# A change to a kernel

A Trainium2 kernel in raw Bass. Each change is traced through the code before it is run; then its result is given, and at the end why.

## The inputs

From the reference program:

~~~python
kernel_name = 'mk_metaformer_d2_conv_nhwc384_r4_b9c3c1'
~~~

The reference program's inputs, by name, type and shape:

~~~text
x: float32 [16, 32, 32, 96]
L0_conv_Wc: float32 [96, 96]
L0_conv_bc: float32 [96]
L0_conv_Wo: float32 [96, 96]
L0_conv_bo: float32 [96]
L0_conv_W1h: float32 [2, 96]
L0_conv_b1h: float32 [2]
L0_conv_W2h: float32 [1024, 8]
L0_conv_b2h: float32 [1024]
L0_conv_W1w: float32 [2, 96]
L0_conv_b1w: float32 [2]
L0_conv_W2w: float32 [1024, 8]
L0_conv_b2w: float32 [1024]
L0_ffn_gate_w: float32 [96, 4]
L0_ffn_gate_b: float32 [4]
L0_ffn_w1: float32 [4, 96, 384]
L0_ffn_b1: float32 [4, 384]
L0_ffn_w2: float32 [4, 384, 96]
L0_ffn_b2: float32 [4, 96]
L1_conv_W_in: float32 [96, 428]
L1_conv_W_conv: float32 [3, 3, 1, 224]
L1_conv_b_conv: float32 [224]
L1_conv_dt_bias: float32 [12]
L1_conv_A_log: float32 [12]
L1_conv_D_param: float32 [12]
L1_conv_gamma: float32 [192]
L1_conv_beta: float32 [192]
L1_conv_W_out: float32 [192, 96]
L1_ffn_gate_w: float32 [96, 4]
L1_ffn_gate_b: float32 [4]
L1_ffn_w1: float32 [4, 96, 384]
L1_ffn_b1: float32 [4, 384]
L1_ffn_w2: float32 [4, 384, 96]
L1_ffn_b2: float32 [4, 96]
~~~

## The kernel

This version passes the check below. Parts that the changes do not touch are left out, as marked.

~~~python
from contextlib import ExitStack
import concourse.bass as bass
from concourse import mybir
ALU = mybir.AluOpType
ACT = mybir.ActivationFunctionType
AX = mybir.AxisListType
F32 = mybir.dt.float32
F32R = mybir.dt.float32r
P = 128
IMG, SIDE, D = 16, 32, 96
PACK = P // SIDE
G = IMG // PACK
Q = 4
NQ = SIDE // Q
NT = G * NQ
BANK = 512
# ... lines 17 to 19 left out
NEXP, HID = 4, 384
NC = NEXP * HID // P
CPE = HID // P
INNER, NH, HD, NS = 192, 12, 16, 16
CONV = INNER + 2 * NS
XB = CONV + NS
TAPS = 9
CENTRE = TAPS // 2
# ... lines 28 to 33 left out
SLOTS = 2
CONVD = CONV + NH
PARTS = [0, 2 * SLOTS * Q * P, 3 * SLOTS * Q * P]
# ... lines 37 to 39 left out
SPLIT = max(SPLITS[-1], PARTS[-1])
# ... lines 41 to 54 left out
class Chain:
    def __init__(self, eng, sem):
        self.eng, self.sem, self.base, self.n = eng, sem, 0, 0
    def done(self, ins):
        ins.then_inc(self.sem, 1)
        self.n += 1
    def wait(self):
        self.eng.wait_ge(self.sem, self.base + self.n)
    def link(self, ins):
        self.done(ins)
        self.wait()
# ... lines 66 to 71 left out
def metaformer(nc, inp, out, stop=9):
    with ExitStack() as ctx:
        def sb(name, shape, dt=F32):
# ... lines 75 to 77 left out
        ps = ctx.enter_context(nc.psum_tensor("ps", [P, 8, BANK], F32))
        xr = sb("residual", [P, G, SIDE, D])
# ... lines 80 to 83 left out
        whole = consts[:, 3 * P:4 * P]
        tri = consts[:, 4 * P:4 * P + SIDE]
        lower = consts[:, 4 * P + SIDE:CONSTS].rearrange("p (a b) -> p a b", b=NEXP)
# ... lines 87 to 94 left out
        b2 = sb("b2", [D, NEXP])
        gw = sb("gw", [D + 1, NEXP])
        xn = sb("xn", [P, SIDE, D])
        rounded = sb("rounded", [P, 2, SPLIT], F32R)
        w1r, w2r, xtr, hidr, gwr = (rounded[:, :, a:b] for a, b in zip(SPLITS[:-1], SPLITS[1:]))
        w2r = w2r.rearrange("p s (c d) -> p s c d", d=D)
        hidr = hidr.rearrange("p s (r n) -> p s r n", r=RING)
        xtr = xtr.rearrange("p s (t n) -> p s t n", t=2)
        x3, rest, wtap, wrest, wright, wz = (rounded[:, :, a:b] for a, b in zip(PARTS[:-1], PARTS[1:]))
        x3 = x3.rearrange("p s (n k t) -> p s n k t", n=2, k=SLOTS)
        rest = rest[:, 0, :].rearrange("p (k t) -> p k t", k=SLOTS)
        wtap = wtap.rearrange("p s (n y c) -> p s n y c", n=2, y=ROWS3)
        wrest = wrest[:, 0, :].rearrange("p (y c) -> p y c", y=ROWS3)
# ... lines 108 to 114 stand in the diff
                n *= s
            ap = arena[:, top[0]:top[0] + n]
            top[0] += n
            assert top[0] <= ARENA, top[0]
            names = "abcd"[:len(shape)]
# ... lines 120 to 126 stand in the diff
        rhs0 = part(NV)
        w2z = part(2, SIDE * SIDE)
        xt0 = part(2 * BANK)
        vc = part(SIDE, NV)
        vh = part(SIDE, D)
        oh = part(SIDE, D)
        yb = part(2, 2 * SIDE)
        ywt = part(2 * SIDE)
        yt = part(2, P)
        row_max = part(SIDE)
        row_sum = part(SIDE)
        row_inv = part(SIDE)
# ... lines 139 to 145 stand in the diff
        gd = part(Q, NEXP)
        gth = part(Q, NEXP)
        gn = part(Q, NEXP)
        ge = part(Q, NEXP)
        gmask = part(Q, NEXP)
        gcmp = part(Q, NEXP, NEXP)
# ... lines 152 to 195 stand in the diff
        ones_set, prep_pe, prep_done = sem("ones_set"), sem("prep_pe"), sem("prep_done")
        stage_end, waited = sem("stage_end"), sem("waited")
        var_ready, rstd_ready = sem("var_ready"), sem("rstd_ready")
        m_ln, m_b01_pe, m_b01_ev = sem("m_ln"), sem("m_b01_pe"), sem("m_b01_ev")
        m_v_pe, m_v_ev, m_yb, m_yt_pe, m_yt_ev = (sem(n) for n in ("m_v_pe", "m_v_ev", "m_yb", "m_yt_pe", "m_yt_ev"))
        m_z_pe, m_sub, m_exp, m_at, m_w_pe, m_w_add = (sem(n) for n in ("m_z_pe", "m_sub", "m_exp", "m_at", "m_w_pe", "m_w_add"))
        ffn_sems = []
        for l in range(2):
            ffn_sems.append({n: sem(f"f{l}_{n}") for n in (
# ... lines 205 to 211 stand in the diff
        def experts_due(t, c, lag):
            first, last = (isinstance(t, int) and t == n for n in (0, NT - 1))
            for before in (0, 1):
                e, n = divmod(c - lag + NC * before, CPE)
                if n == CPE - 1 and 0 <= e < NEXP and not (before and (first or c >= NC)):
                    yield before, e
        def layer_norm(dve, ch, src, dst, n, width, which_eps, count, ready, part=None, own=None):
            if part != 1:
                row_stats(dve, ch, src, n, width, which_eps, own or token_norm)
            if part == 0:
                return
            _, mom, _, has_rstd = own or token_norm
            dve.wait_ge(has_rstd, count)
            mo = mom[:, :, 0:n]
            for r in range(n):
                i = dve.tensor_scalar(dst(r), src(r), mo[:, 0, r:r + 1], mo[:, 5, r:r + 1], ALU.subtract, ALU.mult)
# ... lines 228 to 230 left out
        y_norm = (stats_y, moments_y, s["var_y"], s["rstd_y"])
        def row_stats(dve, ch, src, n, width, which_eps, own):
            sums, mom, has_var, _ = own
            for r in range(n):
                i = dve.bn_stats(sums[:, r, :], src(r))
                ch.done(i)
            ch.wait()
            sv = sums[:, 0:n, :]
            mo = mom[:, :, 0:n]
            ch.done(dve.tensor_tensor(mo[:, 0, :], sv[:, :, 1], sv[:, :, 4], ALU.add))
            ch.done(dve.tensor_tensor(mo[:, 1, :], sv[:, :, 1], sv[:, :, 4], ALU.subtract))
# ... lines 242 to 245 left out
            dve.tensor_scalar(mo[:, 4, :], mo[:, 3, :], 1.0 / width, which_eps, ALU.mult, ALU.add).then_inc(has_var, 1)
        def rstd(pool, n, count, own=None):
# ... lines 248 to 250 left out
        LN_FFN0 = G
# ... lines 252 to 268 left out
        def quad(g, r, lag):
            i = row(g, r, lag)
            return None if i is None or i % Q else i // Q
        T_AHEAD, U_LAG = 3, 11
        BETWEEN = (T_AHEAD + U_LAG) // Q + 1
        def before_t(g, k):
            return g * (3 * NQ) + (k + 2 * (max(0, k - (BETWEEN - 1)) if isinstance(g, int) else k - (BETWEEN - 1)))
        def before_u(g, c):
            return g * (3 * NQ) + (2 * c + (min(c + BETWEEN, NT) if isinstance(g, int) else c + BETWEEN))
        @block.sync
        def _(sp_):
            sp_.dma_start(consts[:, :], inp["consts"]).then_inc(const_in, 16)
            for g in range(G):
                if g:
                    sp_.wait_ge(x_in, 64 * g)
                for b in range(PACK):
                    sp_.dma_start(xr[b * SIDE:(b + 1) * SIDE, g, :, :],
                                  inp["x"][g * PACK + b].rearrange("h w d -> w h d")).then_inc(x_in, 16)
                if g == 0:
                    sp_.dma_start(wc[0:D, 0:D], inp["Wc"]).then_inc(mix_in, 16)
                    sp_.dma_start(wc[0:D, D:D + 1], inp["bc"]).then_inc(mix_in, 16)
                    sp_.dma_start(wo_t[0:D, :], inp["WoT"]).then_inc(mix_in, 16)
                    sp_.dma_start(bo[D:D + 1, :], inp["bo"]).then_inc(mix_in, 16)
                    sp_.dma_start(rhs0[0:D + 1, 2 * D:NV], inp["W1T"]).then_inc(mix_in, 16)
                    sp_.wait_ge(ones_set, 1)
                    for m in range(2):
                        for c in range(SEG):
                            sp_.dma_start(w2z[8 * c:8 * c + 8, m, c * P:(c + 1) * P], inp["W2T"][m, c]).then_inc(mix_in, 16)
                        sp_.dma_start(w2z[64:65, m, :], inp["b2z"][m]).then_inc(mix_in, 16)
            def ffn_weights(l):
                w = inp["ffn"][l]
                sp_.dma_start(w1[0:D, :].rearrange("p (e h) -> p e h", h=HID), w["w1"].rearrange("e d h -> d e h")).then_inc(ffn_in, 16)
                sp_.dma_start(w1[D:D + 1, :], w["b1"]).then_inc(ffn_in, 16)
                sp_.dma_start(w2[:, :, :], w["w2"].rearrange("e (c p) d -> p (e c) d", p=P)).then_inc(ffn_in, 16)
                sp_.dma_start(b2[:, :], w["b2T"]).then_inc(ffn_in, 16)
                sp_.dma_start(gw[0:D, :], w["gate_w"]).then_inc(ffn_in, 16)
# ... lines 305 to 311 stand in the diff
                    sp_.dma_start(wtap0[D + n:D + n + 1, CENTRE, CONV:CONV + NH], inp["dt_bias"]).then_inc(ssm_in, 16)
                sp_.dma_start(winx[0:D, :], inp["Win_x"]).then_inc(ssm_in, 16)
                for n in range(2):
                    sp_.dma_start(wtap0[D + n:D + n + 1, CENTRE, 0:CONV], inp["b_conv"]).then_inc(ssm_in, 16)
                sp_.dma_start(wcv[0:D, :, :], inp["W_conv"].partition_broadcast(D)).then_inc(ssm_in, 16)
                sp_.dma_start(a_log, inp["A_log"].partition_broadcast(P)).then_inc(ssm_in, 16)
                sp_.dma_start(d_par, inp["D_param"].partition_broadcast(P)).then_inc(ssm_in, 16)
                sp_.dma_start(gamma[0:D, :], inp["gamma"]).then_inc(ssm_in, 16)
# ... lines 320 to 332 stand in the diff
            ch = Chain(pool, pool_chain)
            def ffn(f, ln_before):
                def tile(t, par=None):
                    par = t % 2 if par is None else par
                    last = isinstance(t, int) and t == NT - 1
                    for n, c in enumerate(POOL_CHUNKS):
                        pool.wait_ge(f["gelu"], t * NC + (c + 1))
                        r = c % RING
# ... lines 341 to 346 stand in the diff
            ch.link(pool.memset(yt[:, :, :], 1.0))
            pool.memset(w2z[:, :, :], 0.0).then_inc(ones_set, 1)
            with pool.Fori(0, G) as g:
                rstd(pool, SIDE, g + 1)
            if stop >= 2:
# ... lines 352 to 361 stand in the diff
                    need(pool, s["d_pe"], g * SIDE + (Q * c + i + 1 - Q))
# ... lines 363 to 368 stand in the diff
                def decayed(g, i):
                    pool.wait_ge(s["state"], g * SIDE + (i + 1))
                    if i % Q == 0:
                        pool.wait_ge(s["ex"], g * NQ + (i // Q + 1))
                    pool.tensor_tensor(st1[:, :, :], st[:, :, :],
                                       ex3[:, i // Q % 2, 2, i % Q, :].unsqueeze(2).to_broadcast([P, NH, HD]), ALU.mult).then_inc(s["s1"], 1)
                def step(g, r):
# ... lines 376 to 381 stand in the diff
                        steps_from(g, c, 1)
                        pool.wait_ge(s["w"], g * NQ + (c + 1))
                        scaled(c, xw, wdt[:, :, :], "xw")
                        scaled(c, xd, d_par.unsqueeze(1).to_broadcast([P, Q, NH]), "xd")
                    if (c := quad(g, r, 6)) is not None:
                        steps_from(g, c, 2)
                    if (c := quad(g, r, 7)) is not None:
                        steps_from(g, c, 3)
                    if (c := quad(g, r, 9)) is not None:
                        rstd(pool, Q, g * NQ + (c + 1), y_norm)
                    if (k := quad(g, r, -6)) is not None:
                        rstd(pool, Q, g * NQ + (LN_MIX1 + k + 1))
                steps_of_rows(pool, step)
            if stop >= 4:
                ffn(ffn_sems[1], LN_FFN1)
        @block.scalar
        def _(act):
            act.sem_inc(m_b01_ev, 2)
            with act.Fori(0, G) as g:
                def evacuate(k, dst):
                    act.wait_ge(m_b01_pe, g * (2 * NQ) + (k + 1))
                    act.copy(dst, bank(k % 2)[0:dst.shape[0], 0:dst.shape[1]]).then_inc(m_b01_ev, 1)
                evacuate(0, xt0[0:D, 0:BANK])
                for r in range(SIDE // 2):
                    q = r // 2 + 1
                    if r % 2 == 0 and q < NQ:
                        evacuate(q, xt0[0:D, q % 2 * BANK:(q % 2 + 1) * BANK])
# ... lines 409 to 438 left out
            if stop >= 2:
                act.wait_ge(stage_end, 1)
                act.wait_ge(ffn_in, 16 * 6)
                ffn(ffn_sems[0])
            if stop >= 3:
                act.wait_ge(ssm_in, 16 * 13)
                act.activation(a_exp, a_log, ACT.Exp).then_inc(act_chain, 1)
                act.sem_inc(s["b0_ev"], 1)
                act.wait_ge(prep_done, 2)
                def spread(g, k):
                    act.wait_ge(s["b0_pe"], before_t(g, k) + 1)
                    act.copy(x3[0:D, 0, 0, k % SLOTS, :], bank(0)[0:D, :]).then_inc(s["hi"], 1)
                def moved(dst, src, side):
                    dst, src = (a.rearrange("p s (a w) -> p s a w", w=SIDE) for a in (dst, src))
# ... lines 453 to 459 left out
                def shift_rest(g, k):
                    here = x3[:, :, 0, k % SLOTS, :]
                    moved(x3[third[3], :, 1, k % SLOTS, :], here[third[1]], 1)
                    for n, half in enumerate((0, 1, 0)):
                        ins = moved(rest[third[n], k % SLOTS, :].unsqueeze(1), here[third[2], half:half + 1], 1)
                    ins.then_inc(s["x3"], 1)
                def conv_tanh(g, i):
                    act.wait_ge(s["cv"], g * SIDE + (i + 1))
                    need(act, s["cv_ev"], g * SIDE + i)
                    act.activation(th[:, 0:CONV], bank(1 + i % 2)[:, 0:CONV], ACT.Tanh).then_inc(s["cv_th"], 1)
                def decays(g, c):
                    act.wait_ge(s["cs"], g * NQ + (c + 1))
                    act.activation(ex3[:, c % 2, :, :, :].rearrange("p a b c -> p (a b c)"), bank(7)[:, 0:3 * Q * NH], ACT.Exp).then_inc(s["ex"], 1)
                def pair_decay(g, i):
                    act.wait_ge(s["d_pe"], g * SIDE + (i + 1))
                    act.activation(ll[:, i % 2, :, :].rearrange("p a b -> p (a b)"), bank(4)[:, 0:NH * SIDE], ACT.Exp).then_inc(s["l"], 1)
                def z_tanh(g, q, n):
                    act.wait_ge(s["z_pe"], g * (2 * NQ) + (2 * q + n + 1))
                    need(act, s["z_ev"], g * (2 * NQ) + (2 * q + n))
                    act.activation(thz[0:D, :], bank(3)[0:D, :], ACT.Tanh).then_inc(s["z_th"], 1)
# ... lines 480 to 482 left out
                def step(g, r):
                    if (i := row(g, r, 0)) is not None:
                        conv_tanh(g, i)
                    if (k := quad(g, r, 1 - T_AHEAD)) is not None:
                        shift_rest(g, k)
                    if (c := quad(g, r, 5)) is not None:
                        decays(g, c)
                    if (c := quad(g, r, U_LAG)) is not None:
                        affine(g, c, 0)
                    if (q := quad(g, r, 4)) is not None:
                        z_tanh(g, q, 0)
                    if (q := quad(g, r, 5)) is not None:
                        z_tanh(g, q, 1)
                    if (c := quad(g, r, U_LAG)) is not None:
                        affine(g, c, 1)
                    if (k := quad(g, r, -T_AHEAD)) is not None:
                        spread(g, k)
                    if (i := row(g, r, 5)) is not None:
                        pair_decay(g, i)
                    if (k := quad(g, r, -T_AHEAD)) is not None:
                        shift_most(g, k)
                    if (q := quad(g, r, 3)) is not None:
# ... lines 505 to 507 left out
            if stop >= 4:
                act.wait_ge(stage_end, 3)
                act.wait_ge(ffn_in, 16 * 12)
                ffn(ffn_sems[1])
        @block.tensor
        def _(pe):
# ... lines 514 to 522 stand in the diff
                def bank01(k):
                    pe.wait_ge(m_b01_ev, g * (2 * NQ) + (k + 1))
                def to_columns(q):
                    pe.wait_ge(m_ln, g * NQ + (q + 1))
                    bank01(q)
                    for i in range(Q):
                        ins = pe.transpose(bank(q % 2)[0:D, i * P:(i + 1) * P], xn[:, Q * q + i, :], ident)
                    ins.then_inc(m_b01_pe, 1)
                to_columns(0)
                pe.wait_ge(m_w_add, g * NQ + NQ)
                for r in range(SIDE // 2):
# ... lines 534 to 536 left out
                            to_columns(q + 1)
                        pe.wait_ge(m_b01_ev, g * (2 * NQ) + (2 + q + 1))
                    if r >= 2:
                        pe.wait_ge(m_v_ev, g * (SIDE // 2) + (r - 1))
                    for i in range(2):
                        h = 2 * r + i
# ... lines 543 to 549 stand in the diff
                pe.wait_ge(m_yt_ev, g + 1)
                for m in range(2):
                    for n in range(2):
                        ins = pe.matmul(bank(6 - 2 * m + n), yt[0:65, m, :], w2z[0:65, m, n * BANK:(n + 1) * BANK], start=True, stop=True)
                    ins.then_inc(m_z_pe, 1)
                for m in range(2):
                    pe.wait_ge(m_at, g * 2 + (m + 1))
                    for q in range(NQ):
                        if m == 0:
# ... lines 559 to 565 stand in the diff
                                pb = slice(b * SIDE, (b + 1) * SIDE)
                                val = vh[pb, w, :] if m == 0 else vc[pb, w, 0:D]
                                ins = pe.matmul(bank(2 * m + q % 2)[pb, i * D:(i + 1) * D], at[pb, m, :, w], val, start=True, stop=True)
                        ins.then_inc(m_b01_pe if m == 0 else m_w_pe, 1)
            def product(dst, left, right, start=True, stop=True):
                pe.matmul(dst, left[0], right[0], start=start, stop=False)
                pe.matmul(dst, left[1], right[0], start=False, stop=False)
                return pe.matmul(dst, left[0], right[1], start=False, stop=stop)
            def halves(a):
                return a[:, 0], a[:, 1]
            def ffn(f):
                def x_in_columns(t):
                    pe.wait_ge(f["ln"], t + 1)
                    need(pe, f["xt"], t)
                    for i in range(Q):
                        ins = pe.transpose(bank(4)[0:D, i * P:(i + 1) * P], xn4[:, i, :], ident)
                    ins.then_inc(f["xt_pe"], 1)
                def y_in_rows(t, e):
                    pe.wait_ge(f["y_ev"], t * NEXP + (e + 1))
                    need(pe, f["comb"], t * NEXP + (e - 1))
                    for i in range(Q):
                        ins = pe.transpose(bank(6 + e % 2)[:, i * D:(i + 1) * D], yte[0:D, e % 2, i * P:(i + 1) * P], ident[0:D, 0:D])
                    ins.then_inc(f["yt_pe"], 1)
# ... lines 589 to 598 left out
                def tile(t, par=None):
# ... lines 600 to 604 left out
                    for c in range(2 * NC if last else NC):
                        if c < NC:
                            up(t, par, c)
                        if c == 0:
                            for i in range(Q):
                                ins = product(bank(5)[:, i * NEXP:(i + 1) * NEXP], halves(xtr[0:D + 1, :, par, i * P:(i + 1) * P]), halves(gwr[0:D + 1, :, :]))
                            ins.then_inc(f["gate_pe"], 1)
# ... lines 612 to 620 left out
            if stop >= 2:
                pe.wait_ge(stage_end, 1)
                ffn(ffn_sems[0])
            if stop >= 3:
                pe.wait_ge(prep_done, 2)
                def to_columns(g, k):
                    pe.wait_ge(s["ln"], g * NQ + (k + 1))
                    pe.wait_ge(s["b0_ev"], before_t(g, k) + 1)
                    for i in range(Q):
                        ins = pe.transpose(bank(0)[0:D, i * P:(i + 1) * P], xn[:, k % 2 * Q + i, :], ident)
                    ins.then_inc(s["b0_pe"], 1)
                def conv(g, i):
# ... lines 633 to 639 left out
                    dst = bank(1 + i % 2)
                    for y in rows:
                        slot = (h + y) // Q % SLOTS
                        tokens = slice((h + y) % Q * P, ((h + y) % Q + 1) * P)
                        c = CONV if y else CONVD
                        for n in range(2):
                            for x_part, w_part in ((0, 0), (0, 1), (1, 0)):
                                pe.matmul(dst[:, 0:c], x3[:, x_part, n, slot, tokens], wtap[:, w_part, n, y + 1, 0:c],
                                          start=(y == 0 and n == x_part == w_part == 0), stop=False)
                        k = D if y else D + 2
                        ins = pe.matmul(dst[:, 0:c], rest[0:k, slot, tokens], wrest[0:k, y + 1, 0:c], start=False, stop=(y == rows[-1]))
                    ins.then_inc(s["cv"], 1)
                def z_columns(g, q, n):
                    need(pe, s["z_ev"], g * (2 * NQ) + (2 * q + n))
                    if n == 0:
                        need(pe, s["o_add"], g * NQ + (q - 2))
                    product(bank(3)[0:D, :], halves(wz[0:D, :, n, :]), halves(x3[0:D, :, 0, q % SLOTS, :])).then_inc(s["z_pe"], 1)
                def sums(g, c):
                    pe.wait_ge(s["a"], g * NQ + (c + 1))
                    a = av[:, c % 2, :, :].rearrange("p a b -> p (a b)")
                    for n, w in enumerate((upto, later, whole)):
                        ins = pe.matmul(bank(7)[:, n * Q * NH:(n + 1) * Q * NH], w, a, start=True, stop=True)
                    ins.then_inc(s["cs"], 1)
                def pairs(g, i):
# ... lines 664 to 674 stand in the diff
                    c, j = i // Q, i % Q
                    if j == 0:
                        pe.wait_ge(s["xdt"], g * NQ + (c + 1))
# ... lines 678 to 687 stand in the diff
                            ins = pe.matmul(bank(5)[pb, n * HD:(n + 1) * HD], mm[pb, i % 2, n, :], xdt[pb, c % 2, j, n, :], start=True, stop=True)
# ... lines 689 to 699 stand in the diff
                    for i in range(Q):
                        ins = pe.transpose(bank(0)[0:D, i * P:(i + 1) * P], u4[:, i, n * D:(n + 1) * D], ident)
                    ins.then_inc(s["b0_pe"], 1)
                def project(g, c):
                    pe.wait_ge(s["gate"], g * NQ + (c + 1))
                    last = 2 * (c + 3)
                    pe.wait_ge(s["z_ev"], g * (2 * NQ) + (min(last, 2 * NT) if isinstance(g, int) else last))
                    for i in range(Q):
                        for n in range(2):
                            ins = pe.matmul(bank(3)[:, i * D:(i + 1) * D], g4[0:D, n, i * P:(i + 1) * P], wout[0:D, n, :], start=(n == 0), stop=(n == 1))
                    ins.then_inc(s["o_pe"], 1)
                def step(g, r):
                    if (i := row(g, r, 0)) is not None:
                        conv(g, i)
                    if (c := quad(g, r, U_LAG)) is not None:
                        u_columns(g, c, 0)
                    if (q := quad(g, r, 4)) is not None:
                        z_columns(g, q, 0)
                    if (q := quad(g, r, 5)) is not None:
                        z_columns(g, q, 1)
                    if (k := quad(g, r, -T_AHEAD)) is not None:
# ... lines 721 to 723 left out
                    if (c := quad(g, r, 5)) is not None:
                        sums(g, c)
                    if (c := quad(g, r, U_LAG)) is not None:
                        u_columns(g, c, 1)
                    if (c := quad(g, r, 14)) is not None:
# ... lines 729 to 732 left out
            if stop >= 4:
                pe.wait_ge(stage_end, 3)
                ffn(ffn_sems[1])
            pe.wait_ge(waited, held[0])
        def split(dve, ch, src, dst):
            ch.link(dve.tensor_copy(dst[:, 0], src))
            return dve.tensor_tensor(dst[:, 1], src, dst[:, 0].bitcast(F32), ALU.subtract)
        def mixer1(dve, ch):
# ... lines 741 to 751 stand in the diff
            for n in range(2):
                ch.done(split(dve, ch, by_row[:, :, 1 - n, 0:CONV], wtap[0:D, :, n, :, 0:CONV]))
            ch.done(split(dve, ch, by_row[:, 1, 1, CONV:CONVD], wtap[0:D, :, 0, 1, CONV:CONVD]))
            ch.link(split(dve, ch, by_row[:, :, 2, 0:CONV], wright[0:D]))
            third = [slice(n * SIDE, (n + 1) * SIDE) for n in range(4)]
            for n in range(2):
                ch.done(dve.tensor_copy(wtap[third[3], :, n, :, 0:CONV], wright[third[n]].bitcast(F32)))
            for n, half in enumerate((0, 0, 1)):
                ch.done(dve.tensor_copy(wrest[third[n], :, 0:CONV], wright[third[2], half].bitcast(F32)))
            bias, parts, picked = wtap0[D:D + 2, CENTRE, :], wrest[D:D + 2, 1, :], wtap0[D:D + 2, 0, :]
            ch.link(dve.tensor_copy(parts, bias))
            ch.link(dve.tensor_tensor(picked, bias, parts.bitcast(F32), ALU.subtract))
            ch.link(dve.tensor_scalar(picked, picked, ident[D:D + 2, D + 1:D + 2], None, ALU.mult))
            ch.link(dve.scalar_tensor_tensor(parts, parts.bitcast(F32), ident[D:D + 2, D:D + 1], picked, ALU.mult, ALU.add))
            dve.sem_inc(prep_done, 1)
            dve.memset(st[:, :, :], 0.0).then_inc(s["state"], 1)
            def conv_silu(g, i):
                b = bank(1 + i % 2)
                dve.wait_ge(s["cv_th"], g * SIDE + (i + 1))
                ch.done(dve.tensor_copy(dtr[:, i // Q % 2, i % Q, :], b[:, CONV:CONV + NH]))
                dve.scalar_tensor_tensor(xbc[:, i // Q % 2, i % Q, 0:CONV], th[:, 0:CONV], 1.0, b[:, 0:CONV], ALU.add, ALU.mult).then_inc(s["cv_ev"], 1)
            def weigh(g, c):
                dve.wait_ge(s["ex"], g * NQ + (c + 1))
                dve.tensor_tensor(wdt[:, :, :], dt[:, c % 2, :, :], ex3[:, c % 2, 1, :, :], ALU.mult).then_inc(s["w"], 1)
            def attend(g, i):
                dve.wait_ge(s["l"], g * SIDE + (i + 1))
                ch.link(dve.tensor_tensor(gmk, bank(4)[:, NH * SIDE:NH * SIDE + SIDE], tri, ALU.mult))
                dve.tensor_tensor(mm[:, i % 2, :, :], ll[:, i % 2, :, :], gmk.unsqueeze(1).to_broadcast([P, NH, SIDE]), ALU.mult).then_inc(s["m"], 1)
            def gather(g, i):
                c, j = i // Q, i % Q
                y = yy[:, c % 2, j, :].rearrange("p (h e) -> p h e", e=HD)
                heads = bank(5)[:, 0:2 * INNER].rearrange("p (a h e) -> p a h e", a=2, e=HD)
                dve.wait_ge(s["y_pe"], g * SIDE + (i + 1))
                ch.link(dve.tensor_tensor(y, heads[:, 1], ex3[:, c % 2, 0, j, :].unsqueeze(2).to_broadcast([P, NH, HD]), ALU.mult))
                dve.tensor_tensor(y, y, heads[:, 0], ALU.add).then_inc(s["y"], 1)
                dve.wait_ge(s["s1"], g * SIDE + (i + 1))
                dve.wait_ge(s["ds_pe"], g * SIDE + (i + 1))
                if i % SIDE == SIDE - 1:
                    dve.memset(st[:, :, :], 0.0).then_inc(s["state"], 1)
                else:
                    dve.tensor_tensor(st[:, :, :], st1[:, :, :], bank(6)[:, 0:INNER].rearrange("p (h e) -> p h e", e=HD), ALU.add).then_inc(s["state"], 1)
                if j == 0:
                    dve.wait_ge(s["xd"], g * NQ + (c + 1))
                dve.wait_ge(s["y"], g * SIDE + (i + 1))
                ch.done(dve.tensor_tensor(y, y, xd[:, c % 2, j, :, :], ALU.add))
            flat = lambda a: a.rearrange("p a b -> p (a b)")
            def time_steps_begin(g, q):
                x = flat(dtr[:, q % 2, :, :])
                ch.wait()
# ... lines 801 to 807 stand in the diff
                u, r, r2, p = sp[:, 1, :], sp[:, 2, :], sp[:, 3, :], sp[:, 4, :]
                ch.link(dve.tensor_scalar(r, u, 2.0, None, ALU.add))
                ch.link(dve.reciprocal(r, r))
                ch.link(dve.tensor_tensor(r, r, u, ALU.mult))
                ch.link(dve.tensor_tensor(r2, r, r, ALU.mult))
                ch.link(dve.tensor_scalar(p, r2, 1.0 / 15, None, ALU.mult))
                for k in (13, 11, 9, 7, 5, 3):
                    ch.link(dve.scalar_tensor_tensor(p, p, 1.0 / k, r2, ALU.add, ALU.mult))
                ch.link(dve.scalar_tensor_tensor(p, p, 1.0, r, ALU.add, ALU.mult))
                ch.link(dve.scalar_tensor_tensor(flat(dt[:, q % 2, :, :]), p, 2.0, sp[:, 5, :], ALU.mult, ALU.add))
                dve.tensor_tensor(av[:, q % 2, :, :], dt[:, q % 2, :, :], neg_a.unsqueeze(1).to_broadcast([P, Q, NH]), ALU.mult).then_inc(s["a"], 1)
# ... lines 819 to 821 left out
            def z_silu(g, q, n):
                dve.wait_ge(s["z_th"], g * (2 * NQ) + (2 * q + n + 1))
                need(dve, s["gate"], g * NQ + (q - 1))
                dve.scalar_tensor_tensor(szt[0:D, q % 2, n, :], thz[0:D, :], 1.0, bank(3)[0:D, :], ALU.add, ALU.mult).then_inc(s["z_ev"], 1)
            def gate(g, c):
                dve.wait_ge(s["b0_ev"], before_u(g, c) + 3)
                dve.wait_ge(s["z_ev"], g * (2 * NQ) + (2 * c + 2))
                ch.done(dve.tensor_tensor(g4[0:D, 0, :], g4[0:D, 0, :], szt[0:D, c % 2, 0, :], ALU.mult))
                dve.tensor_tensor(g4[0:D, 1, :], g4[0:D, 1, :], szt[0:D, c % 2, 1, :], ALU.mult).then_inc(s["gate"], 1)
# ... lines 831 to 833 left out
            def add_output(g, c):
                dve.wait_ge(s["o_pe"], g * NQ + (c + 1))
                rows = quad_rows(g, c)
                dve.tensor_tensor(rows, rows, bank(3)[:, 0:Q * D].rearrange("p (a b) -> p a b", b=D), ALU.add).then_inc(s["o_add"], 1)
            def norm_y(g, c, part):
                if part == 0:
                    ch.wait()
                layer_norm(dve, ch, lambda n: yy[:, c % 2, n, :], lambda n: u4[:, n, :], Q, INNER, 1e-5, g * NQ + (c + 1), s["u"], part, y_norm)
            def norm_x(g, k, part):
                layer_norm(dve, ch, lambda n: quad_rows(g, k)[:, n, :], lambda n: xn[:, k % 2 * Q + n, :], Q, D, 1e-6, g * NQ + (LN_MIX1 + k + 1), s["ln"], part)
            def step(g, r):
                ch.wait()
                if (c := quad(g, r, 12)) is not None:
                    gate(g, c)
                if (i := row(g, r, 0)) is not None:
                    conv_silu(g, i)
                if (c := quad(g, r, 10)) is not None:
                    norm_y(g, c, 1)
                if (k := quad(g, r, -5)) is not None:
                    norm_x(g, k, 1)
                if (c := quad(g, r, 5)) is not None:
# ... lines 855 to 862 stand in the diff
                    z_silu(g, q, 1)
                if (k := quad(g, r, -T_AHEAD)) is not None:
                    low(g, k)
                if (c := quad(g, r, 14)) is not None:
# ... lines 867 to 872 stand in the diff
                    norm_x(g, k, 0)
                if (q := quad(g, r, 3)) is not None:
                    time_steps_begin(g, q)
            steps_of_rows(dve, step, lambda g: ch.enter(g, SSMC), lambda: ch.leave(G - 1, SSMC))
            dve.wait_ge(s["o_add"], G * NQ)
        @block.vector
        def _(dve):
            ch = Chain(dve, dve_chain)
            ch.done(dve.memset(xt0[D:D + 1, :], 1.0))
            ch.done(dve.memset(rhs0[D:D + 1, 0:D], 0.0))
            dve.wait_ge(mix_in, 16 * 23)
            ch.done(dve.tensor_copy(rhs0[0:D, 0:D], wo_t[0:D, :]))
            dve.wait_ge(prep_pe, 1)
            ch.done(dve.tensor_copy(rhs0[0:D, D:2 * D], bank(5)[0:D, 0:D]))
            ch.wait()
            dve.tensor_tensor(rhs0[D:D + 1, D:2 * D], bank(5)[D:D + 1, 0:D], bo[D:D + 1, :], ALU.add).then_inc(prep_done, 1)
            dve.sem_inc(m_w_add, NQ)
            def normalise(g):
                dve.wait_ge(x_in, g * 64 + 64)
                layer_norm(dve, ch, lambda r: xr[:, g, r, :], lambda r: xn[:, r, :], SIDE, D, 1e-6, g + 1, m_ln)
            def group(g):
                dve.wait_ge(m_v_ev, g * (SIDE // 2) + SIDE // 2)
                ch.done(dve.tensor_copy(yb[:, 0, :].rearrange("p (e h) -> p e h", e=2), vc[:, :, 2 * D:2 * D + 2].rearrange("p h e -> p e h")))
                ch.link(dve.tensor_copy(yb[:, 1, :].rearrange("p (e h) -> p e h", e=2), vc[:, :, 2 * D + 2:NV].rearrange("p h e -> p e h")))
                dve.transpose(ywt, yb[:, 1, :]).then_inc(m_yb, 1)
                ch.done(dve.transpose(vh[:, :, :].rearrange("p w d -> p d w"), vc[:, :, 0:D].rearrange("p h d -> p d h")))
                ch.done(dve.tensor_tensor(xr[:, g, :, :], xr[:, g, :, :], vc[:, :, D:2 * D], ALU.add))
                for m in range(2):
# ... lines 901 to 903 left out
                    dve.tensor_tensor(sc[:, :, :], z, row_max.unsqueeze(2).to_broadcast([P, SIDE, SIDE]), ALU.subtract).then_inc(m_sub, 1)
# ... lines 905 to 909 left out
                ch.wait()
# ... lines 911 to 926 left out
            def ffn(f, ln_before):
# ... lines 928 to 931 left out
                def combine(t, par, e):
                    dve.wait_ge(f["yt_pe"], t * NEXP + (e + 1))
                    need(dve, f["comb"], t * NEXP + e)
                    for i in range(Q):
                        row = token_rows(t)[:, i, :]
                        ins = dve.scalar_tensor_tensor(row, bank(6 + e % 2)[:, i * D:(i + 1) * D], gm[:, par, i, e:e + 1], row, ALU.mult, ALU.add)
                    ins.then_inc(f["comb"], 1)
# ... lines 939 to 945 left out
                def gate_rank(t):
                    dve.wait_ge(f["gate_d"], t + 1)
                    other = gd[:, :, :].unsqueeze(2).to_broadcast([P, Q, NEXP, NEXP])
                    own = gd[:, :, :].unsqueeze(3).to_broadcast([P, Q, NEXP, NEXP])
# ... lines 950 to 970 left out
                def tile(t, par=None):
# ... lines 972 to 975 left out
                    for c in range(2 * NC if last else NC):
# ... lines 977 to 993 left out
                        for before, e in experts_due(t, c, LAG + 3):
                            if e == 0:
                                ch.wait()
# ... lines 997 to 1003 left out
                dve.wait_ge(stage_end, 1 if ln_before == LN_FFN0 else 3)
                dve.wait_ge(ffn_in, 96 if ln_before == LN_FFN0 else 192)
# ... lines 1006 to 1014 left out
                dve.wait_ge(f["comb"], NT * NEXP)
            dve.sem_inc(stage_end, 1)
            if stop >= 2:
                ffn(ffn_sems[0], LN_FFN0)
                dve.sem_inc(stage_end, 1)
            if stop >= 3:
                mixer1(dve, ch)
                dve.sem_inc(stage_end, 1)
            if stop >= 4:
                ffn(ffn_sems[1], LN_FFN1)
                dve.sem_inc(stage_end, 1)
# ... lines 1026 to 1034 left out
    one = k // SIDE == l // SIDE
# ... lines 1036 to 1067 left out
~~~

## The check

Each version is built for the chip and then run in the instruction-level simulator with its race detector on. The run must end, and the outputs must be finite and agree with the reference within bounds. A version can fail by a data race, a semaphore race, a deadlock, NaN or inf, wrong values, a read of memory that it has not written, or a refusal by the build. The simulator fills memory that was never written with NaN and refuses most reads of bytes that still belong to an earlier tile. The race detector takes semaphore waits and drains, with what follows from them, as order. Queue order serves between TensorE's matmuls and transposes, except in the row-tile case below; on another engine it does not order a compute instruction's write after an earlier compute instruction's read, whatever the distance. It also counts as data races, when nothing orders them, two engines on one PSUM bank and 32-partition quadrant, reads included; two matmuls from different row tiles of one tiling mode into one bank and quadrant; and two Pool instructions in which different Q7 cores both read or both write the same 16 partitions, the cores being counted from each operand's start partition. A wait on an engine's compute instruction covers its earlier compute instructions. Most reads of SBUF or PSUM bytes last written under another tensor's name are refused, padding included.

## Change 1, to the kernel above

~~~diff
--- before.py
+++ after.py
@@ -108,7 +108,7 @@
         wright = wright.rearrange("p s (y c) -> p s y c", y=ROWS3)
         wz = wz.rearrange("p s (n d) -> p s n d", n=2)
         arena = sb("arena", [P, ARENA])
-        top = [0]; tops = []
+        top = [0]
         def part(*shape):
             n = 1
             for s in shape:
@@ -120,7 +120,7 @@
             if len(shape) == 1:
                 return ap
             return ap.rearrange(f"p ({' '.join(names)}) -> p {' '.join(names)}", **dict(zip(names[1:], shape[1:])))
-        tops.append(top[0]); top[0] = 0
+        top[0] = 0
         wc = part(D + 1)
         wo_t = part(D)
         bo = part(D)
@@ -139,7 +139,7 @@
         sc = part(SIDE, SIDE)
         at = part(2, SIDE, SIDE)
         ohw = vh
-        tops.append(top[0]); top[0] = 0
+        top[0] = 0
         xn4 = part(Q, D)
         hid = part(RING, BANK)
         yte = part(2, BANK)
@@ -152,44 +152,50 @@
         geq = part(Q, NEXP, NEXP)
         gcol = part(4, Q)
         gm = part(2, Q, NEXP)
-        tops.append(top[0]); top[0] = 0
-        xbc = part(2, Q, XB)
-        after = top[0]
+        prep = top[0]
         wz0 = part(2, D)
         winx = part(CONV)
         wcv = part(TAPS, CONV)
         wtap0 = part(TAPS, CONVD)
         a_log = part(NH)
         a_exp = part(NH)
-        top[0] = after
-        szt = part(2, 2, BANK)
-        rr = part(Q, NH, SIDE)
-        yy = part(2, Q, INNER)
-        dtr = part(2, Q, NH)
-        th = part(BANK)
-        thz = part(BANK)
+        keep = top[0]
         neg_a = part(NH)
         d_par = part(NH)
         gamma = part(2)
         beta = part(2)
         wout = part(2, D)
+        rest_of_arena = top[0]
+        top[0] = 0
+        xbc = part(2, Q, XB)
+        szt = part(2, 2, BANK)
+        yy = part(2, Q, INNER)
+        dtr = part(2, Q, NH)
+        th = part(CONV)
+        thz = part(BANK)
+        ll = part(2, NH, SIDE)
+        mm = part(2, NH, SIDE)
+        gmk = part(SIDE)
+        st = part(NH, HD)
+        st1 = part(NH, HD)
+        u4 = part(Q, INNER)
+        assert 2 * Q * XB <= prep and top[0] <= keep
+        top[0] = rest_of_arena
         sp = part(6, Q * NH)
         dt = part(2, Q, NH)
         av = part(2, Q, NH)
         ex3 = part(2, 3, Q, NH)
         wdt = part(Q, NH)
-        ll = part(2, NH, SIDE)
-        gmk = part(SIDE)
-        mm = part(2, NH, SIDE)
-        bt = part(2, Q, SIDE)
+        bt = part(Q, SIDE)
+        b_apart = part(2, Q, P)
         ct = part(2, Q, SIDE)
         xdt = part(2, Q, NH, HD)
         xw = part(2, Q, NH, HD)
         xd = part(2, Q, NH, HD)
-        st = part(NH, HD)
-        st1 = part(NH, HD)
-        u4 = part(Q, INNER)
         g4 = part(2, BANK)
+        rr = part(Q, NH, SIDE)
+        spare = xn[:, 2 * Q:, :].rearrange("p a b -> p (a b)")
+        b_rows, c_apart = (spare[:, n * 2 * Q * P:(n + 1) * 2 * Q * P].rearrange("p (k q t) -> p k q t", k=2, q=Q) for n in range(2))
         const_in, mix_in, ffn_in, x_in = sem("const_in"), sem("mix_in"), sem("ffn_in"), sem("x_in")
         ssm_in, x_out = sem("ssm_in"), sem("x_out")
         dve_chain, pool_chain, act_chain = sem("dve_chain"), sem("pool_chain"), sem("act_chain")
@@ -205,7 +211,7 @@
                 "ln", "xt_pe", "xt", "gate_pe", "gate_d", "tanh", "up", "gelu", "low", "low_pool", "down", "y_ev", "yt_pe", "comb")})
         s = {n: sem("s_" + n) for n in (
             "ln", "b0_pe", "b0_ev", "hi", "x3", "cv", "cv_th", "cv_ev", "z_pe", "z_th", "z_ev", "raw", "exp_dt", "a", "cs", "ex",
-            "w", "bt", "r", "xdt", "xw", "xd", "d_pe", "l", "m", "y_pe", "y", "ds_pe", "s1", "state", "u", "gate", "o_pe", "o_add", "var_y", "rstd_y")}
+            "w", "folded", "bt", "apart", "r", "xdt", "xw", "xd", "d_pe", "l", "m", "y_pe", "y", "ds_pe", "s1", "state", "u", "gate", "o_pe", "o_add", "var_y", "rstd_y")}
         block = ctx.enter_context(nc.Block())
         def bank(b, n=1):
             return ps[:, b:b + n, :].rearrange("p a b -> p (a b)")
@@ -305,7 +311,7 @@
                 sp_.dma_start(gw[D:D + 1, :], w["gate_b"]).then_inc(ffn_in, 16)
             ffn_weights(0)
             if stop >= 3:
-                sp_.wait_ge(stage_end, 2)
+                sp_.wait_ge(stage_end, 1)
                 sp_.dma_start(wz0[0:D, :, :], inp["Win_z"]).then_inc(ssm_in, 16)
                 sp_.dma_start(wtap0[0:D, CENTRE, CONV:CONV + NH], inp["Win_dt"]).then_inc(ssm_in, 16)
                 for n in range(2):
@@ -320,13 +326,19 @@
                 sp_.dma_start(beta[0:D, :], inp["beta"]).then_inc(ssm_in, 16)
                 sp_.dma_start(wout[0:D, :, :], inp["W_out"]).then_inc(ssm_in, 16)
             if stop >= 4:
+                sp_.wait_ge(stage_end, 2)
                 ffn_weights(1)
-            sp_.wait_ge(stage_end, stop if stop < 4 else 4)
+            if stop < 4:
+                sp_.wait_ge(stage_end, stop)
             sp_.wait_ge(ffn_in, 96)
             for g in range(G):
+                if stop >= 4:
+                    sp_.wait_ge(ffn_sems[1]["comb"], (g + 1) * NQ * NEXP)
                 for b in range(PACK):
                     sp_.dma_start(out[g * PACK + b].rearrange("h w d -> w h d"),
                                   xr[b * SIDE:(b + 1) * SIDE, g, :, :]).then_inc(x_out, 16)
+            if stop >= 4:
+                sp_.wait_ge(stage_end, 4)
             sp_.wait_ge(x_out, 16 * IMG)
         @block.gpsimd
         def _(pool):
@@ -341,6 +353,19 @@
                         pool.tensor_tensor(hidr[:, 1, r, :], hid[:, r, :], hidr[:, 0, r, :].bitcast(F32), ALU.subtract).then_inc(f["low_pool"], 1)
                         if n == 0 and not last:
                             rstd(pool, Q, t + (ln_before + 2))
+                        if ln_before == LN_FFN0 and isinstance(t, int) and t == NT - 2:
+                            fold(n)
+                def fold(n):
+                    if n == 0:
+                        pool.wait_ge(ssm_in, 16 * 13)
+                        ch.link(pool.tensor_scalar(winx[0:D, :], winx[0:D, :], 0.5, None, ALU.mult))
+                        ch.done(pool.tensor_scalar(wz0[0:D, :, :], wz0[0:D, :, :], 0.5, None, ALU.mult))
+                        ch.done(pool.tensor_scalar(wtap0[D:D + 2, CENTRE, 0:CONV], wtap0[D:D + 2, CENTRE, 0:CONV], 0.5, None, ALU.mult))
+                    for t in range(2 * n, min(2 * n + 2, TAPS)):
+                        ch.done(pool.tensor_tensor(wtap0[0:D, t, 0:CONV], winx[0:D, :], wcv[0:D, t, :], ALU.mult))
+                    if 2 * n < TAPS <= 2 * n + 2:
+                        ch.wait()
+                        pool.sem_inc(s["folded"], 1)
                 rstd(pool, Q, ln_before + 1)
                 tiles(pool, tile)
             ch.done(pool.memset(half_neg[:, :], -0.5))
@@ -352,10 +377,13 @@
                 ffn(ffn_sems[0], LN_FFN0)
             if stop >= 3:
                 pool.wait_ge(stage_end, 2)
-                ch.done(pool.memset(rounded[:, :, 0:PARTS[4]].bitcast(F32), 0.0))
+                pool.memset(rounded[:, :, PARTS[2]:PARTS[4]].bitcast(F32), 0.0).then_inc(ones_set, 1)
+                ch.done(pool.memset(rounded[:, :, 0:PARTS[2]].bitcast(F32), 0.0))
+                ch.done(pool.memset(b_rows, 0.0))
                 ch.link(pool.memset(xbc[:, :, :, CONV:XB], 0.0))
                 pool.memset(rest[D:D + 2, :, :].bitcast(F32), 1.0).then_inc(ones_set, 1)
                 pool.wait_ge(prep_done, 2)
+                pool.wait_ge(ones_set, 3)
                 def steps_from(g, c, i):
                     if i == 0:
                         pool.wait_ge(s["a"], g * NQ + (c + 1))
@@ -363,6 +391,16 @@
                     pool.tensor_tensor(
                         rr[:, i, :, :], av[:, c % 2, i, :].unsqueeze(2).to_broadcast([P, NH, SIDE]),
                         tri.unsqueeze(1).to_broadcast([P, NH, SIDE]), ALU.mult).then_inc(s["r"], 1)
+                def images_apart(g, c):
+                    pool.wait_ge(s["bt"], g * NQ + (c + 1))
+                    own = whole.rearrange("p (b n) -> p b n", b=PACK).unsqueeze(1)
+                    def spread(dst, src, n):
+                        dst = dst.rearrange("p q (b n) -> p q b n", b=PACK)[:, :, :, 0:n]
+                        shape = [P, Q, PACK, n]
+                        return pool.tensor_tensor(dst, src.unsqueeze(2).to_broadcast(shape), own[:, :, :, 0:n].to_broadcast(shape), ALU.mult)
+                    spread(b_apart[:, c % 2], bt[:, :, :], SIDE)
+                    spread(c_apart[:, c % 2], ct[:, c % 2], SIDE)
+                    spread(b_rows[:, c % 2], xbc[:, c % 2, :, INNER:INNER + NS], NS).then_inc(s["apart"], 1)
                 def scaled(c, dst, by, done):
                     xs = xbc[:, c % 2, :, 0:INNER].rearrange("p q (h e) -> p q h e", e=HD)
                     pool.tensor_tensor(dst[:, c % 2], xs, by.unsqueeze(3).to_broadcast([P, Q, NH, HD]), ALU.mult).then_inc(s[done], 1)
@@ -376,6 +414,7 @@
                     if (i := row(g, r, 6)) is not None:
                         decayed(g, i)
                     if (c := quad(g, r, 4)) is not None:
+                        images_apart(g, c)
                         steps_from(g, c, 0)
                         scaled(c, xdt, dt[:, c % 2, :, :], "xdt")
                     if (c := quad(g, r, 5)) is not None:
@@ -514,9 +553,9 @@
             pe.wait_ge(const_in, 16)
             pe.wait_ge(mix_in, 16 * 23)
             held = [0]
-            def apart(g, rounds=G - 1):
+            def apart():
                 pe.sem_inc(waited, 1)
-                held[0] += 1 if isinstance(g, int) else rounds
+                held[0] += G
             pe.matmul(bank(5)[0:D + 1, 0:D], wc[0:D, 0:D + 1], wo_t[0:D, :], start=True, stop=True).then_inc(prep_pe, 1)
             pe.wait_ge(prep_done, 1)
             with pe.Fori(0, G) as g:
@@ -543,7 +582,7 @@
                         ins = pe.matmul(bank(2 + r % 2)[:, i * 256:i * 256 + NV], xt0[0:D + 1, h % (2 * Q) * P:(h % (2 * Q) + 1) * P], rhs0[0:D + 1, :], start=True, stop=True)
                     ins.then_inc(m_v_pe, 1)
                 pe.wait_ge(m_yb, g + 1)
-                apart(g, G)
+                apart()
                 for m, src in enumerate((yb[:, 0, :], ywt)):
                     ins = pe.transpose(bank(4)[0:64, m * P:(m + 1) * P], src, ident)
                 ins.then_inc(m_yt_pe, 1)
@@ -559,7 +598,7 @@
                             bank01(NQ + q)
                         elif q >= 2:
                             pe.wait_ge(m_w_add, g * NQ + (NQ + q - 1))
-                        apart(g, G)
+                        apart()
                         for i in range(Q):
                             w = Q * q + i
                             for b in range(PACK):
@@ -664,11 +703,8 @@
                     c = i // Q
                     need(pe, s["m"], g * SIDE + i)
                     if i % Q == 0:
-                        pe.wait_ge(s["bt"], g * NQ + (c + 1))
-                    apart(g)
-                    for b in range(PACK):
-                        pb = slice(b * SIDE, b * SIDE + NS)
-                        pe.matmul(bank(4)[b * SIDE:(b + 1) * SIDE, NH * SIDE:NH * SIDE + SIDE], bt[pb, c % 2, i % Q, :], ct[pb, c % 2, i % Q, :], start=True, stop=True)
+                        pe.wait_ge(s["apart"], g * NQ + (c + 1))
+                    pe.matmul(bank(4)[:, NH * SIDE:NH * SIDE + SIDE], b_apart[:, c % 2, i % Q, :], ct[:, c % 2, i % Q, :], start=True, stop=True)
                     pe.wait_ge(s["r"], g * SIDE + (i + 1))
                     pe.matmul(bank(4)[:, 0:NH * SIDE], later, rr[:, i % Q, :, :].rearrange("p a b -> p (a b)"), start=True, stop=True).then_inc(s["d_pe"], 1)
                 def scan(g, i):
@@ -678,10 +714,7 @@
                     need(pe, s["y"], g * SIDE + i)
                     pe.wait_ge(s["m"], g * SIDE + (i + 1))
                     pe.wait_ge(s["state"], g * SIDE + (i + 1))
-                    apart(g)
-                    for b in range(PACK):
-                        pb = slice(b * SIDE, b * SIDE + NS)
-                        pe.matmul(bank(5)[b * SIDE:(b + 1) * SIDE, INNER:2 * INNER], ct[pb, c % 2, j, :], st[pb, :, :].rearrange("p a b -> p (a b)"), start=True, stop=True)
+                    pe.matmul(bank(5)[:, INNER:2 * INNER], c_apart[:, c % 2, j, :], st[:, :, :].rearrange("p a b -> p (a b)"), start=True, stop=True)
                     for n in range(NH):
                         for b in range(PACK):
                             pb = slice(b * SIDE, (b + 1) * SIDE)
@@ -689,11 +722,7 @@
                     ins.then_inc(s["y_pe"], 1)
                     if j == 0:
                         pe.wait_ge(s["xw"], g * NQ + (c + 1))
-                        apart(g)
-                    for b in range(PACK):
-                        pb = slice(b * SIDE, (b + 1) * SIDE)
-                        ins = pe.matmul(bank(6)[pb, 0:INNER], xbc[pb, c % 2, j, INNER:INNER + 2 * NS], xw[pb, c % 2, j, :, :].rearrange("p a b -> p (a b)"), start=True, stop=True)
-                    ins.then_inc(s["ds_pe"], 1)
+                    pe.matmul(bank(6)[:, 0:INNER], b_rows[:, c % 2, j, :], xw[:, c % 2, j, :, :].rearrange("p a b -> p (a b)"), start=True, stop=True).then_inc(s["ds_pe"], 1)
                 def u_columns(g, c, n):
                     pe.wait_ge(s["u"], g * NQ + (c + 1))
                     pe.wait_ge(s["b0_ev"], before_u(g, c) + (n + 1))
@@ -741,11 +770,7 @@
             dve.wait_ge(ssm_in, 16 * 13)
             dve.wait_ge(act_chain, 1)
             ch.done(dve.tensor_scalar(neg_a, a_exp, -1.0, None, ALU.mult))
-            ch.done(dve.tensor_scalar(wz0[0:D, :, :], wz0[0:D, :, :], 0.5, None, ALU.mult))
-            ch.done(dve.tensor_scalar(wtap0[D:D + 2, CENTRE, 0:CONV], wtap0[D:D + 2, CENTRE, 0:CONV], 0.5, None, ALU.mult))
-            for t in range(TAPS):
-                ch.done(dve.scalar_tensor_tensor(wtap0[0:D, t, 0:CONV], winx[0:D, :], 0.5, wcv[0:D, t, :], ALU.mult, ALU.mult))
-            ch.wait()
+            dve.wait_ge(s["folded"], 1)
             dve.wait_ge(ones_set, 2)
             ch.done(split(dve, ch, wz0[0:D, :, :], wz[0:D]))
             by_row = wtap0[0:D].rearrange("p (y x) c -> p y x c", y=ROWS3)
@@ -801,7 +826,7 @@
                 dve.scalar_tensor_tensor(sp[:, 0, :], x, -1.0, x, ALU.mult, ALU.max).then_inc(s["raw"], 1)
                 ch.done(dve.tensor_scalar(sp[:, 5, :], x, 0.0, None, ALU.max))
                 dve.wait_ge(s["cv_ev"], g * SIDE + (Q * q + Q))
-                ch.done(dve.transpose(bt[:, q % 2, :, :], xbc[:, q % 2, :, INNER:INNER + SIDE]))
+                ch.done(dve.transpose(bt[:, :, :], xbc[:, q % 2, :, INNER:INNER + SIDE]))
                 dve.transpose(ct[:, q % 2, :, :], xbc[:, q % 2, :, INNER + NS:INNER + NS + SIDE]).then_inc(s["bt"], 1)
             def time_steps(g, q):
                 dve.wait_ge(s["exp_dt"], g * NQ + (q + 1))
@@ -855,8 +880,6 @@
                     weigh(g, c)
                 if (q := quad(g, r, 4)) is not None:
                     z_silu(g, q, 0)
-                if (q := quad(g, r, 4)) is not None:
-                    time_steps(g, q)
                 if (i := row(g, r, 6)) is not None:
                     gather(g, i)
                 if (q := quad(g, r, 5)) is not None:
@@ -867,6 +890,8 @@
                     add_output(g, c)
                 if (i := row(g, r, 5)) is not None:
                     attend(g, i)
+                if (q := quad(g, r, 4)) is not None:
+                    time_steps(g, q)
                 if (c := quad(g, r, 9)) is not None:
                     norm_y(g, c, 0)
                 if (k := quad(g, r, -6)) is not None:
~~~

### Trace

1. Hunks in order.
- `tops` dropped.
- Arena: `wz0..a_exp` sit above the FFN buffers at `prep`; `xbc..u4` start at 0; `th` is CONV wide; `bt` has one slot; new `b_apart`; `b_rows`, `c_apart` are cut from `xn[:, 8:, :]`.
- New semaphores `folded`, `apart`.
- SSM loads wait `stage_end` 1; `ffn_weights(1)` waits 2; output stores wait `comb` per group.
- Pool `fold(n)` inside FFN 0 at tile NT-2.
- Pool memsets split, extra `ones_set` increment, `wait_ge(ones_set, 3)`.
- Pool `images_apart` at lag 4.
- `apart()` simplified; `pairs` and `scan` use full 128-row matmuls into banks 4, 5, 6.
- DVE scaling replaced by a wait on `folded`.
- `bt` transpose single-slot; `time_steps` moved behind `attend`.

2. Arena, in floats. `xbc..u4`: 1920+2048+1536+96+224+512+768+768+32+192+192+768 = 9056. `prep` = 384+512·RING+1024+256 = 1664+512·RING; the prep buffers add 192+224+2016+2124+24 = 4580, so `keep` = 6244+512·RING. The new assert needs RING ≥ 6; RING is left out. Above `keep` come 220+9392, giving 18928 at RING 6. The mixer 0 layout is about 19589 with NV 196, and ARENA already holds it. `spare` is 24·96 = 2304 ≥ 2048.

3. Early SSM loads. They land above `prep`, outside `xn4`, `hid`, `yte` and the gate buffers, over mixer 0 buffers only. `sp_.wait_ge(stage_end, 1)` follows the DVE end of mixer 0. `st` may overlap the prep buffers: its memset follows the last `ch.link` of the prep, which covers the earlier DVE reads, and `a_log` is covered by `dve.wait_ge(act_chain, 1)`. Other engines touch the buffers that overlap the prep buffers only behind `prep_done` 2. Closed.

4. `fold` counts. n=0 writes taps 0,1; n=3 taps 6,7; n=4 tap 8, and `8 < 9 <= 10` raises `folded`. This needs five entries in `POOL_CHUNKS` and a static t = 30; both definitions are left out. `ch.link` on the `winx` scaling orders it before the products. 0.5·winx·wcv equals the removed expression. `wtap0[0:D, t, 0:CONV]` is disjoint from the loaded columns CONV:CONV+NH.

5. Neighbours of `fold(0)` on Pool. Sequence at t = 30, n = 0:
- `tensor_tensor(hidr[:, 1, r, :], hid[:, r, :], ...)` increments `low_pool`; then `rstd`.
- `ch.link(winx[0:D])`: the wait covers everything earlier.
- `ch.done(wz0[0:D])`, partitions 0..95.
- `ch.done(pool.tensor_scalar(wtap0[D:D + 2, CENTRE, 0:CONV], ...))`: operands start at partition 96, so counted from the start partition, core 0 reads and writes partitions 96, 97.
- two products on partitions 0..95, `ch.done` only.
- n = 1: `pool.wait_ge(f["gelu"], t * NC + (c + 1))`, then `tensor_tensor(hidr[:, 1, r, :], ...)` over 128 partitions from 0, where core 6 reads and writes partitions 96..111.

Do two different cores touch the group 96..111 with nothing between? The check counts both-read and both-write on the same 16 partitions, so disjoint bytes do not excuse the pair. The next `ch.wait()` is at n = 4. The `gelu` wait is on ScalarE; it can follow only from Pool increments that another engine waits on. The latest such, `low_pool` of n = 0 and the `rstd` increment, are issued before the bias scaling, and `pool_chain` is waited on by Pool. The Trainium skill, "GPSIMD Engine Reference", states that consecutive Pool instructions are no barrier between cores. The bias scaling and the n = 1 `hidr` subtraction are unordered on every schedule: a data race.

6. The comparable access in stage 3. `pool.memset(rest[D:D + 2, ...])` also starts at partition 96, with `ch.link` before it and `pool.wait_ge(ones_set, 3)` after it. That one is fenced on both sides; the one in `fold` only before.

7. `ones_set`: 1 from `w2z`, 2 from `PARTS[2]:PARTS[4]`, 3 from `rest`, all from Pool. `dve.wait_ge(ones_set, 2)` covers `wtap`, `wrest`. Are the zeros of `x3` and `rest` still ahead of ScalarE's `spread`? `spread` waits `b0_pe`, which waits `s["ln"]`, which waits the `rstd` count, and Pool issues that `rstd` after `wait_ge(ones_set, 3)`. The same chain covers the zero columns `xbc[..., 224:240]`.

8. Single-slot `bt`. DVE writes quad c at r = 4c+3; Pool reads after `s["bt"]` ≥ c+1. The overwrite for c+1 is at r = 4c+7; `attend(4c)` at r = 4c+5 waits `l`, which follows `d_pe`, which follows `pe.wait_ge(s["apart"], ...)`. `apart` sits on the third spread and covers the first two. The same chain protects the third spread's read of `xbc` against `conv_silu` at r = 4c+8.

9. Reuse of slot c % 2 by Pool. `b_apart` of c-2 is last read in `pairs(4c-5)`, covered by `attend` at r = 4c. `c_apart`, `b_rows` are last read in `scan(4c-5)`, covered by `gather` at r = 4c+1 through `y_pe` and `ds_pe`. Both precede the transpose at r = 4c+3 that raises `bt`. For c = 2: `gather(3)` at r = 9, transpose at r = 11.

10. New matmuls. `b_apart[k, (b n)] = bt[k, n]·whole[k, 32b+n]`; `whole` is taken as the same-image mask, its construction partly left out. Rows 16..31 of each `bt` block hold C, but the matching `ct` rows come from columns 224:240, which are zero. `c_apart` has zero rows there, times a finite `st`. `b_rows` columns 16..31 are zeroed by `pool.memset(b_rows, 0.0)`; `b_apart` and `c_apart` are written whole before the first read. The removed blocks took only `waited` increments and the `bt` wait, replaced by `apart`. `held` is G·(1+2·NQ), matching the remaining increments. The per-head matmuls in bank 5 keep one row tile per quadrant.

11. Moved `time_steps(q)` at r = 4q+4. `gather(4q-2)` needs `decayed`, first in Pool's step; `attend(4q-1)` needs `steps_from(q-1, 3)` from r = 4q+3. Neither waits on `s["a"]` of q in the printed lines; the place of `pairs` and `scan` in the PE step is left out.

12. Stores. Group g waits `comb` ≥ 32(g+1): 32, 64, 96, 128, the last equal to NT·NEXP. `token_rows` is left out; with tile t in group t // 8 the last write to `xr[:, g]` is covered. `ffn_weights(1)` gains a wait and loses none that matters.

13. Weighing. The unseen constants (RING, `POOL_CHUNKS`, `tiles`) could give a refusal or a deadlock, but the printed lines show neither. The one fault that follows from printed lines is step 5: the Pool scaling of `wtap0[D:D + 2]` and the next 128-partition `hidr` subtraction meet on partitions 96..111 from different cores without order, in FFN 0 at tile 30, before mixer 1 starts. The forecast is a data race.

Verdict before the run: it fails with a data race (chance of passing: 24 in 100).

### Result

The version failed with a data race.

~~~text
RaceCondition: Serialization hazard (Pool instruction with Q7 core 0 reading SBUF partitions 96-111 then Pool instruction with Q7 core 6 reading SBUF partitions 96-111): the earlier instruction is Pool instruction #232 and engine Pool is only synchronized with Pool instructions through #230 when the current instruction issues; two Q7 cores both reading, or both writing, the same 16 SBUF partitions at the same time can corrupt data and hang the Pool engine (seen on trn2 hardware). Make the Pool engine wait for the earlier instruction's completion before it issues the current one.
Earlier instruction:
I-272 :  PL TensorScalarPtr out=[dt.float32@arena_set+1928112:[[20000, 2], [1, 224]]] in=[dt.float32@arena_set+1928112:[[20000, 2], [1, 224]], 0.5] op0=AluOpType.mult reverse0=False op1=AluOpType.bypass reverse1=False apply_transpose=False is_tensor_scalar_addr=False is_scalar_tensor_tensor=False is_tensor_tensor_scan=False negate_second_output=False  update:S[pool_chain]++1
Current instruction:
I-276 :  PL TensorTensor wait:S[f0_gelu]>=364 out=[dt.float32r@rounded_set+12036:[[13576, 128], [1, 512]]] in=[dt.float32@arena_set+1920:[[20000, 128], [1, 512]], dt.float32@rounded_set+5248:[[13576, 128], [1, 512]]] op=AluOpType.subtract  update:S[f0_low_pool]++1
~~~

## Trying a fix

Step 5 found this fault. Pool #232 is its `wtap0[D:D + 2, CENTRE, 0:CONV]` scaling, core 0 on partitions 96-111. The `hidr` subtraction meets it as core 6, while #230, the linked `winx` scaling, is the last covered. A completion wait must follow #232.

~~~diff
--- before.py
+++ after.py
@@ -361,5 +361,5 @@
                         ch.link(pool.tensor_scalar(winx[0:D, :], winx[0:D, :], 0.5, None, ALU.mult))
                         ch.done(pool.tensor_scalar(wz0[0:D, :, :], wz0[0:D, :, :], 0.5, None, ALU.mult))
-                        ch.done(pool.tensor_scalar(wtap0[D:D + 2, CENTRE, 0:CONV], wtap0[D:D + 2, CENTRE, 0:CONV], 0.5, None, ALU.mult))
+                        ch.link(pool.tensor_scalar(wtap0[D:D + 2, CENTRE, 0:CONV], wtap0[D:D + 2, CENTRE, 0:CONV], 0.5, None, ALU.mult))
                     for t in range(2 * n, min(2 * n + 2, TAPS)):
                         ch.done(pool.tensor_tensor(wtap0[0:D, t, 0:CONV], winx[0:D, :], wcv[0:D, t, :], ALU.mult))
~~~

`ch.link` raises the same `pool_chain` count as `ch.done` and adds only a wait by Pool on its own issued instructions, so no count shifts and no deadlock arises. The link on `winx` fences the earlier side. The `rest[D:D + 2]` memset already has both fences. What remains is risk from mixer 1, which this run did not reach: the single `bt` slot, the new spreads and the moved `time_steps`. Their printed orders hold, so passing is likely. Chance of passing: 80 in 100.

The patched version passed the check.

The run confirms that a completion wait after the bias scaling clears the report, and that mixer 1 and the rest, which the failing run never reached, pass the check; the patched version was not run on a chip. This cures the fault and keeps the whole change. It gives up one overlap: the products for taps 0 and 1, on partitions 0-95, now wait too, though only the next `hidr` subtraction needed it. No other printed place needs mending.

## Why change 1 failed

The deciding rule comes from the check and the message: two Q7 cores may not both read, or both write, the same 16 partitions unordered, whatever the bytes.

Before the change this scaling ran on VectorE, in `mixer1`, so it was no part of a pair of Pool instructions. The `rest[D:D + 2]` memset already started at partition 96 on Pool, with `ch.link` before it; the `prep_done` wait after it covered it, because VectorE raised that count only after `dve.wait_ge(ones_set, 2)`.

The message reports corruption and hangs on trn2. The Trainium skill, "GPSIMD Engine Reference", confirms that consecutive Pool instructions are no barrier.

The trace in hindsight. Step 5 decided it and holds. Its skill citation supports only the missing barrier; the core counting came from the check.

Step 12 is false in "`ffn_weights(1)` gains a wait": `sp_.wait_ge(stage_end, 2)` already preceded it, ahead of the SSM loads; the wait only moved.

Steps 2, 4, 10, 11 and 12 rested on left-out lines. The message settles RING: its offset 1928112 is 96·20000 + 8112, and 8112 − 3376 = 4736 = 1664 + 512·6, so `keep` = 9316 ≥ 9056, and 18928 fits the 20000-float arena. The patched version keeps `fold`, `images_apart`, the moved `time_steps` and the stores, which closes those doubts in the simulator. No second fault showed.

To carry over. When an instruction is moved onto Pool, count the cores of each operand from that operand's start partition. Compare them with those of every Pool instruction before or after it that no wait on the earlier one's completion separates from it. Disjoint bytes do not clear such a pair if two different cores both read or both write the same 16 partitions.
